# Weighted-sum phase: weight loads moved to the scalar queue, and the window accumulation placed one step later on the vector engine

A Trainium2 kernel in raw Bass, reviewed for correctness before it was run.

## The reference

~~~python
import numpy as np
import jax
import jax.numpy as jnp
def _softmax(x, axis=-1):
    return jax.nn.softmax(x, axis=axis)
def _gelu(x):
    return jax.nn.gelu(x, approximate=True)
def _silu(x):
    return jax.nn.silu(x)
def _sigmoid(x):
    return jax.nn.sigmoid(x)
def _layernorm(x, axis=-1, eps=1e-05):
    m = jnp.mean(x, axis=axis, keepdims=True)
    v = jnp.var(x, axis=axis, keepdims=True)
    return (x - m) / jnp.sqrt(v + eps)
def _scatter_add(tgt, idx, src, axis=0):
    return tgt.at[idx].add(src)
def _segment_sum(src, seg, n):
    return jax.ops.segment_sum(src, seg, n)
kernel_name = 'mk_gnn_preln_d2_gnn_r8_749532'
def setup_inputs(seed: int=0):
    np.random.seed(seed)
    _w = jnp.asarray
    def _rec_inputs():
        import jax
        import jax.numpy as jnp
        _gk = jax.random.key(seed)
        x = -0.0006008 + 1.001 * jax.random.normal(jax.random.fold_in(_gk, 1), (6250, 128), jnp.float32)
        _s = jax.random.randint(jax.random.fold_in(_gk, 2), (100000,), 0, 6250, jnp.int32)
        _d = jax.random.randint(jax.random.fold_in(_gk, 3), (100000,), 0, 6250, jnp.int32)
        _loop = jnp.arange(6250, dtype=jnp.int32)
        src = jnp.concatenate([_s, _d, _loop])
        dst = jnp.concatenate([_d, _s, _loop])
        _o = jnp.argsort(dst, stable=True)
        src = src[_o]
        dst = dst[_o]
        edge_attr_128 = -0.000128692 + 0.999872 * jax.random.normal(jax.random.fold_in(_gk, 11), (206250, 128), jnp.float32)
        edge_type_4 = jax.random.randint(jax.random.fold_in(_gk, 13), (206250,), 0, 4, jnp.int32)
        return (x, src, dst, edge_attr_128, edge_type_4)
    x, src, dst, edge_attr_128, edge_type_4 = _rec_inputs()
    def _L0_gnn_setup():
        import jax, jax.numpy as jnp
        import numpy as np
        N = 2500
        DEG = 16
        E = N * DEG
        DIM = 128
        H = 8
        HD = DIM // H
        HE = 8
        SCALE = HD ** (-0.5)
        key = jax.random.key(seed)
        ks = jax.random.split(key, 10)
        s = 0.05
        x = jax.random.normal(ks[0], (N, DIM), jnp.float32)
        edges = jax.random.normal(ks[1], (E, DIM), jnp.float32)
        src = jnp.repeat(jnp.arange(N, dtype=jnp.int32), DEG)
        off = jnp.tile(jnp.arange(1, DEG + 1, dtype=jnp.int32), N)
        dst = (src + off) % N
        edge_index = jnp.stack([src, dst], axis=0)
        Wq = jax.random.normal(ks[2], (DIM, DIM), jnp.float32) * s
        Wk = jax.random.normal(ks[3], (DIM, DIM), jnp.float32) * s
        Wv = jax.random.normal(ks[4], (DIM, HE * HD), jnp.float32) * s
        Wek = jax.random.normal(ks[5], (DIM, DIM), jnp.float32) * s
        Wev = jax.random.normal(ks[6], (DIM, HE * HD), jnp.float32) * s
        Wexp = jax.random.normal(ks[7], (H, HE), jnp.float32) * s
        Wout = jax.random.normal(ks[8], (HE * HD, DIM), jnp.float32) * s
        bout = jnp.zeros((DIM,), jnp.float32)
        return {'x': x, 'edges': edges, 'edge_index': edge_index, 'Wq': Wq, 'Wk': Wk, 'Wv': Wv, 'Wek': Wek, 'Wev': Wev, 'Wexp': Wexp, 'Wout': Wout, 'bout': bout}
    _L0_gnn_all = _L0_gnn_setup()
    _L0_gnn_in = {k: v for k, v in _L0_gnn_all.items() if k in ('Wq', 'Wk', 'Wv', 'Wek', 'Wev', 'Wexp', 'Wout', 'bout')}
    del _L0_gnn_all
    def _L1_gnn_setup():
        import jax, jax.numpy as jnp
        import numpy as np
        N_NODES = 12500
        N_EDGES = 75000
        N_REL = 4
        N_HEADS = 4
        DIM = 128
        HEAD_DIM = DIM // N_HEADS
        NEG_SLOPE = 0.2
        key = jax.random.key(seed)
        k1, k2, k3, k4, k5 = jax.random.split(key, 5)
        x = jax.random.normal(k1, (N_NODES, DIM), dtype=jnp.float32)
        edge_index = jax.random.randint(k2, (2, N_EDGES), 0, N_NODES, dtype=jnp.int64)
        edge_types = jax.random.randint(k3, (N_EDGES,), 0, N_REL, dtype=jnp.int64)
        W = jax.random.normal(k4, (N_REL, DIM, DIM), dtype=jnp.float32) * (1.0 / np.sqrt(DIM))
        attn = jax.random.normal(k5, (N_REL, N_HEADS, 2 * HEAD_DIM), dtype=jnp.float32) * 0.1
        return {'x': x, 'edge_index': edge_index, 'edge_types': edge_types, 'W': W, 'attn': attn}
    _L1_gnn_all = _L1_gnn_setup()
    _L1_gnn_in = {k: v for k, v in _L1_gnn_all.items() if k in ('W', 'attn')}
    del _L1_gnn_all
    return {'x': x, 'src': src, 'dst': dst, 'edge_attr_128': edge_attr_128, 'edge_type_4': edge_type_4, 'L0_gnn_Wq': _L0_gnn_in['Wq'], 'L0_gnn_Wk': _L0_gnn_in['Wk'], 'L0_gnn_Wv': _L0_gnn_in['Wv'], 'L0_gnn_Wek': _L0_gnn_in['Wek'], 'L0_gnn_Wev': _L0_gnn_in['Wev'], 'L0_gnn_Wexp': _L0_gnn_in['Wexp'], 'L0_gnn_Wout': _L0_gnn_in['Wout'], 'L0_gnn_bout': _L0_gnn_in['bout'], 'L1_gnn_W': _L1_gnn_in['W'], 'L1_gnn_attn': _L1_gnn_in['attn']}
def reference(x, src, dst, edge_attr_128, edge_type_4, L0_gnn_Wq, L0_gnn_Wk, L0_gnn_Wv, L0_gnn_Wek, L0_gnn_Wev, L0_gnn_Wexp, L0_gnn_Wout, L0_gnn_bout, L1_gnn_W, L1_gnn_attn):
    import jax
    import jax.numpy as jnp
    def _L0_gnn_ref(x, edges, edge_index, Wq, Wk, Wv, Wek, Wev, Wexp, Wout, bout):
        import jax, jax.numpy as jnp
        import numpy as np
        N = 2500
        DEG = 16
        E = N * DEG
        DIM = 128
        H = 8
        HD = DIM // H
        HE = 8
        SCALE = HD ** (-0.5)
        n = x.shape[0]
        src, dst = (edge_index[0], edge_index[1])
        qg = (x @ Wq)[src].reshape(-1, H, HD)
        kg = ((x @ Wk)[dst] * SCALE + edges @ Wek * SCALE).reshape(-1, H, HD)
        scores = jnp.einsum('ehd,ehd->eh', qg, kg)
        scores = scores @ Wexp
        seg_max = jax.ops.segment_max(scores, src, num_segments=n)
        exps = jnp.exp(scores - seg_max[src])
        denom = jax.ops.segment_sum(exps, src, num_segments=n)
        a = exps / denom[src]
        v_e = ((x @ Wv)[dst] + edges @ Wev).reshape(-1, HE, HD)
        agg = jax.ops.segment_sum(a[:, :, None] * v_e, src, num_segments=n)
        self_m = (src == dst).astype(x.dtype)
        self_c = jax.ops.segment_sum(v_e * self_m[:, None, None], src, num_segments=n)
        out = (self_c - agg).reshape(n, HE * HD)
        return out @ Wout + bout
    def _L1_gnn_ref(x, edge_index, edge_types, W, attn):
        import jax, jax.numpy as jnp
        import numpy as np
        N_NODES = 12500
        N_EDGES = 75000
        N_REL = 4
        N_HEADS = 4
        DIM = 128
        HEAD_DIM = DIM // N_HEADS
        NEG_SLOPE = 0.2
        N = x.shape[0]
        R, H, twoD = attn.shape
        D = twoD // 2
        E = edge_types.shape[0]
        x_rel = jnp.einsum('ni,rio->rno', x, W).reshape(R, N, H, D)
        src, dst = (edge_index[0], edge_index[1])
        src_feat = x_rel[edge_types, src]
        dst_feat = x_rel[edge_types, dst]
        a = attn[edge_types]
        cat = jnp.concatenate([src_feat, dst_feat], axis=-1)
        alpha = jnp.sum(cat * a, axis=-1)
        alpha = jnp.where(alpha > 0, alpha, NEG_SLOPE * alpha)
        seg = edge_types * N + dst
        S = R * N
        m = jax.ops.segment_max(alpha, seg, num_segments=S)
        alpha_exp = jnp.exp(alpha - m[seg])
        denom = jax.ops.segment_sum(alpha_exp, seg, num_segments=S)
        w = alpha_exp / denom[seg]
        msg = (src_feat * w[..., None]).reshape(E, H * D)
        out = jax.ops.segment_sum(msg, dst, num_segments=N)
        return out
    edge_index = jnp.stack([src, dst])
    h = jnp.maximum(_layernorm(x, axis=-1), 0.0)
    x = x + _L0_gnn_ref(h, edge_attr_128, edge_index, L0_gnn_Wq, L0_gnn_Wk, L0_gnn_Wv, L0_gnn_Wek, L0_gnn_Wev, L0_gnn_Wexp, L0_gnn_Wout, L0_gnn_bout)
    h = jnp.maximum(_layernorm(x, axis=-1), 0.0)
    x = x + _L1_gnn_ref(h, edge_index, edge_type_4, L1_gnn_W, L1_gnn_attn)
    return x
_drawn_inputs = setup_inputs
def setup_inputs(seed=0):
    import zlib
    import numpy as np
    out = dict(_drawn_inputs(seed))
    spreads = {'L0_gnn_bout': (0.0, 0.1)}
    factors = {'L0_gnn_Wq': 8.0, 'L0_gnn_Wk': 8.0, 'L0_gnn_Wek': 8.0, 'L0_gnn_Wexp': 8.0}
    for name, (base, spread) in spreads.items():
        noise = np.random.default_rng([zlib.crc32(name.encode()), seed]).standard_normal(out[name].shape)
        drawn = base * np.exp(spread * noise) if base else spread * noise
        out[name] = jnp.asarray(drawn.astype(out[name].dtype))
    for name, factor in factors.items():
        out[name] = (out[name] * factor).astype(out[name].dtype)
    return out
~~~

## The kernel before

This version passed the check below.

Parts that the change does not touch are left out, as marked.

~~~python
from contextlib import ExitStack
import concourse.bass as bass
from concourse import mybir
F32 = mybir.dt.float32
BF16 = mybir.dt.bfloat16
I32 = mybir.dt.int32
ALU = mybir.AluOpType
ACT = mybir.ActivationFunctionType
AX_X = mybir.AxisListType.X
P = 128
SLOTS = 6
DEEP = 9
WIDE = 12
BANKS = 3
TILES = 4
GROUP = TILES * P
LOW = -3.0e38
NOWHERE = 4.0e6
SRC1, LO1, DST, HI2, KEY1, DLO1, TYPE, SEG2 = range(8)
SPOT2 = HI2
TAGS = 8
def pipelined(engine, count, stages, slots=SLOTS, start=0, newest_last=False):
# ... lines 23 to 47 left out
def gnn_kernel(nc, x, src, dst, edge_attr, edge_type, Wq, Wk, Wv, Wek, Wev, Wexp, Wout, bout, W_rel, attn, out):
    N, D = x.shape
    E = src.shape[0]
# ... lines 51 to 53 left out
    SCALE = float(D // H0) ** -0.5
    EPS = 1e-5
    SLOPE = 0.2
    WINDOWS = -(-N // P)
    LAST = N - (WINDOWS - 1) * P
    COLS = -(-E // (P * TILES)) * TILES
    TAIL = E - (P - 1) * COLS
    IN_GROUPS = COLS // TILES
    FULL = TAIL // TILES
    GROUPS = (E + WINDOWS * (GROUP - 1)) // GROUP
    NPOS = GROUPS * GROUP
    RUN = NPOS // P
    KV = 2 * D
    PAY = D + TAGS
    SROW = HE + TAGS
    FEAT = D + H1
    YROW = FEAT + 4
    ZROW = H1 + 4
    KEYS2 = WINDOWS * R
    assert HE == 8 and R == 4 and H1 == 4 and D == P and YROW == PAY
    kv_table = nc.dram_tensor("kv_table", [WINDOWS * P, KV], F32).ap()
    by_src = nc.dram_tensor("by_src", [NPOS + WINDOWS * GROUP, PAY], F32).ap()
    values = nc.dram_tensor("values", [NPOS, D], F32).ap()
    scores = nc.dram_tensor("scores", [NPOS, SROW], F32).ap()
    by_dst = nc.dram_tensor("by_dst", [NPOS + WINDOWS * GROUP, YROW], F32).ap()
    alphas = nc.dram_tensor("alphas", [NPOS, ZROW], F32).ap()
    names = [0]
    def sb(stack, shape, dtype=F32):
        names[0] += 1
        return stack.enter_context(nc.sbuf_tensor(f"sb{names[0]}", list(shape), dtype))
    def ps(stack, shape, dtype=F32):
        names[0] += 1
        return stack.enter_context(nc.psum_tensor(f"ps{names[0]}", list(shape), dtype))
    spent = []
    def sem(name):
        names[0] += 1
        spent.append(nc.alloc_semaphore(f"{name}_{names[0]}"))
# ... lines 91 to 95 left out
    def gpsimd_dma_sem(name):
        names[0] += 1
        return nc.alloc_semaphore(f"{name}_{names[0]}")
# ... lines 99 to 111 left out
    base2 = sb(whole, [P, KEYS2])
    window1 = sb(whole, [1, GROUPS], I32)
    window2 = sb(whole, [1, GROUPS], I32)
    clear1 = sb(whole, [1, 2 * WINDOWS], I32)
    clear2 = sb(whole, [1, 2 * WINDOWS], I32)
# ... lines 117 to 155 left out
    with ExitStack() as st:
# ... lines 157 to 162 left out
        with nc.Block() as block:
# ... lines 164 to 176 left out
            def _(dve):
# ... lines 178 to 186 left out
                dve.wait_ge(loaded, 6 * 16)
                v.tensor_scalar(col(SRC1), s, 1.0, None, ALU.add)
                v.tensor_copy(col(DST), d)
                v.tensor_copy(col(TYPE), t)
                then(v.tensor_scalar(part[:, :], s, P - 1, None, ALU.bitwise_and))
                then(v.tensor_scalar(col(LO1), part[:, :], 1.0, None, ALU.add))
                then(v.tensor_scalar(part[:, :], s, 7, None, ALU.arith_shift_right))
                then(v.tensor_scalar(hi1[:, :], part[:, :], 1.0, None, ALU.add))
                v.scalar_tensor_tensor(col(KEY1), col(TYPE), float(P), col(LO1), ALU.mult, ALU.add)
                then(v.tensor_scalar(part[:, :], d, P - 1, None, ALU.bitwise_and))
                then(v.tensor_scalar(col(DLO1), part[:, :], 1.0, None, ALU.add))
                then(v.tensor_scalar(part[:, :], d, 7, None, ALU.arith_shift_right))
                then(v.tensor_scalar(scratch[:, :], part[:, :], float(R), 1.0, ALU.mult, ALU.add))
                then(v.tensor_tensor(col(HI2), scratch[:, :], col(TYPE), ALU.add))
                then(v.tensor_scalar(scratch[:, :], d, float(R), 1.0, ALU.mult, ALU.add))
                then(v.tensor_tensor(col(SEG2), scratch[:, :], col(TYPE), ALU.add))
    def layernorm_relu_input(hn):
        with ExitStack() as st:
# ... lines 205 to 208 left out
            step = sem("step")
            summed = sem("summed")
            rooted = sem("rooted")
            over = stat[:, :].unsqueeze(2).to_broadcast([P, WINDOWS, D])
            with nc.Block() as block:
                @block.vector
                def _(dve):
# ... lines 216 to 222 left out
                    then(v.tensor_reduce(stat[:, :], x_sb[:, :, :], AX_X, ALU.add))
                    then(v.tensor_scalar(stat[:, :], stat[:, :], 1.0 / D, None, ALU.mult))
                    then(v.tensor_tensor(hn[:, :, :], x_sb[:, :, :], over, ALU.subtract))
                    then(v.tensor_tensor(square[:, :, :], hn[:, :, :], hn[:, :, :], ALU.mult))
                    v.tensor_reduce(spread[:, :], square[:, :, :], AX_X, ALU.add).then_inc(summed, 1)
                    dve.wait_ge(rooted, 1)
                    then(v.reciprocal(stat[:, :], spread[:, :]))
                    v.tensor_tensor(hn[:, :, :], hn[:, :, :], over, ALU.mult)
                @block.scalar
                def _(act):
                    act.wait_ge(summed, 1)
                    nc.scalar.activation(spread[:, :], spread[:, :], ACT.Sqrt, bias=eps[:, 0:1],
                                         scale=1.0 / D).then_inc(rooted, 1)
# ... lines 236 to 350 left out
    with ExitStack() as st:
# ... lines 352 to 357 left out
        zero_w = sb(st, [P, WINDOWS])
        group_no = sb(st, [1, GROUPS])
        window_f = [sb(st, [1, GROUPS]) for _ in range(2)]
        ps_total = ps(st, [P, 512])
        ps_before = ps(st, [P, 512])
        numbered = sem("numbered")
        summed = sem("summed")
        used = sem("used")
        step = sem("step")
        sorts = ((count_src, WINDOWS, 1, base1, window1, clear1), (count_dst, KEYS2, R, base2, window2, clear2))
        with nc.Block() as block:
            @block.gpsimd
            def _(pool):
                pool.iota(group_no[:, :], pattern=[[1, GROUPS]], base=0, channel_multiplier=0,
                          allow_small_or_imprecise_dtypes=True).then_inc(numbered, 1)
            @block.tensor
            def _(pe):
                for n, (count, keys, _, _, _, _) in enumerate(sorts):
                    wait(pe, used, n)
                    nc.tensor.matmul(ps_total[:, 0:keys], ones[:, :], count[:, :], start=True, stop=True)
                    nc.tensor.matmul(ps_before[:, 0:keys], before[:, :], count[:, :], start=True,
                                     stop=True).then_inc(summed, 1)
            @block.vector
            def _(dve):
# ... lines 382 to 389 left out
                for n, (_, keys, per, base, window, clear) in enumerate(sorts):
                    dve.wait_ge(summed, n + 1)
                    then(v.tensor_copy(total[:, 0:keys], ps_total[:, 0:keys]))
                    by_window = total[:, 0:keys].rearrange("p (w k) -> p w k", k=per)
                    then(v.tensor_reduce(edges_of[:, :], by_window, AX_X, ALU.add))
                    then(v.tensor_scalar(whole_groups[:, :], edges_of[:, :], float(GROUP - 1), None, ALU.add))
                    then(v.tensor_scalar(whole_groups[:, :], whole_groups[:, :], GROUP.bit_length() - 1, None,
                                         ALU.arith_shift_right))
                    then(v.tensor_copy(groups_of[:, :], whole_groups[:, :]))
                    then(v.tensor_tensor_scan(groups_upto[:, :], groups_of[:, :], zero_w[:, :], 0.0, ALU.add, ALU.add))
                    offset = column[:, 0:keys].rearrange("p (w k) -> p w k", k=per)
                    then(v.tensor_tensor(offset[:, :, 0], groups_upto[:, :], groups_of[:, :], ALU.subtract))
                    then(v.tensor_scalar(offset[:, :, 0], offset[:, :, 0], float(GROUP), None, ALU.mult))
                    for k in range(1, per):
                        then(v.tensor_tensor(offset[:, :, k], offset[:, :, k - 1], by_window[:, :, k - 1], ALU.add))
                    then(v.tensor_tensor(base[:, :], column[:, 0:keys], ps_before[:, 0:keys], ALU.add))
                    v.tensor_scalar(clear[:, 0:WINDOWS], groups_upto[0:1, :], 1.0, 0.0, ALU.subtract, ALU.max)
                    v.tensor_scalar(clear[:, WINDOWS:2 * WINDOWS], group_no[:, 0:WINDOWS],
                                    groups_upto[0:1, WINDOWS - 1:WINDOWS], None, ALU.add)
                    then(v.memset(window_f[0][:, :], 0.0))
                    for w in range(WINDOWS - 1):
# ... lines 411 to 418 left out
    PARTS = 48
# ... lines 420 to 439 left out
    def clear_groups(engine, groups, which, part, cleared):
        with engine.Fori(part * WINDOWS, (part + 1) * WINDOWS) as i:
            g = engine.value_load(which[0:1, bass.ds(i, 1)], min_val=0, max_val=GROUPS + WINDOWS - 1)
            engine.dma_start(groups[bass.ds(g, 1), :, :].rearrange("a p c -> (a p) c"), zeros[:, :]).then_inc(cleared, 16)
    by_src_g = by_src.rearrange("(g p j) c -> g p (j c)", p=P, j=TILES)
# ... lines 445 to 461 left out
    HALF = TILES // 2
    BANK = HALF * (KEYS2 + WINDOWS)
# ... lines 464 to 466 left out
    with ExitStack() as st:
# ... lines 468 to 502 left out
        with nc.Block() as block:
# ... lines 504 to 507 left out
            def _(pool):
                def scatter(i, slot, turn):
# ... lines 510 to 512 left out
                    for j in range(TILES):
                        pool.indirect_dma_start(
                            by_src[:, :], bass.IndirectOffsetOnAxis(ap=index[:, slot, j:j + 1], axis=0),
                            rows[:, slot, j, :], None, bounds_check=NPOS - 1,
                            oob_is_err=False).then_inc(scattered[slot], 16)
                pipelined(pool, IN_GROUPS, [scatter])
# ... lines 519 to 521 left out
            def _(act):
# ... lines 523 to 530 left out
                def copies(i, slot, turn):
# ... lines 532 to 535 left out
                    a.activation(table[:, slot % BANKS, :, :], ps_table[:, :, 0:BANK], ACT.Copy).then_inc(table_copied, 1)
                pipelined(act, IN_GROUPS, [tag, None, copies])
            @block.tensor
            def _(pe):
# ... lines 540 to 581 left out
                def grow_and_spread(i, slot, turn):
                    turn_and_grow(i, slot, turn)
                    spread(i, slot, turn)
                pipelined(pe, IN_GROUPS, [grow_and_spread, None, look_up], newest_last=True)
            @block.vector
            def _(dve):
# ... lines 588 to 626 left out
                def keep_positions(i, slot, turn):
                    dve.wait_ge(spot_ready, i + 1)
                    v.tensor_scalar(rows[:, slot, :, D + SPOT2], spot[:, slot, 1, :], 1.0, None, ALU.add)
                    v.tensor_tensor(index[:, slot, :], spot[:, slot, 0, :], nowhere[:, slot, :],
                                    ALU.add).then_inc(index_ready, 1)
# ... lines 632 to 636 left out
    with ExitStack() as st:
# ... lines 638 to 674 left out
        with nc.Block() as block:
            @block.sync
            def _(sp):
                sp.dma_start(w_e[:, 0, :], Wek).then_inc(weights, 16)
                sp.dma_start(w_e[:, 1, :], Wev).then_inc(weights, 16)
                for h in range(H0):
                    width = D // H0
                    sp.dma_start(w_exp[h * width:(h + 1) * width, :],
                                 Wexp[h:h + 1, :].to_broadcast([width, HE])).then_inc(weights, 16)
                def load(i, slot, turn):
                    wait(sp, edge_turned, i - DEEP + 1)
                    wait(sp, source_ready, i - DEEP + 1)
                    wait(sp, tags_copied, i - DEEP + 1)
                    sp.dma_start(rows[:, slot, :, :].rearrange("p j c -> p (j c)"),
                                 by_src_g[bass.ds(i, 1), :, :].rearrange("a p c -> (a p) c")
                                 ).then_inc(loaded[slot], 16)
                pipelined(sp, GROUPS, [load], DEEP)
            @block.gpsimd
            def _(pool):
                def fetch(i, slot, turn):
# ... lines 695 to 698 left out
                    for j in range(TILES):
                        pool.indirect_dma_start(
                            kv[:, slot, j, :], None, kv_table[:, :],
                            bass.IndirectOffsetOnAxis(ap=target[:, slot, j:j + 1], axis=0)).then_inc(fetched[slot], 16)
                pipelined(pool, GROUPS, [fetch], DEEP)
            @block.scalar
            def _(act):
# ... lines 706 to 726 left out
                def store(i, slot, turn):
# ... lines 728 to 732 left out
                    act.dma_start(scores_g[bass.ds(i, 1), :, :].rearrange("a p c -> (a p) c"),
                                 scored[:, slot, :, :].rearrange("p j c -> p (j c)")).then_inc(stored[slot], 16)
                pipelined(act, GROUPS, [early, None, None, copy_edges, None, late, keep_scores, store], DEEP)
                for s in range(DEEP):
                    act.wait_ge(stored[s], 32 * len(range(s, GROUPS, DEEP)))
            @block.vector
            def _(dve):
                v = nc.vector
                def choose(i, slot, turn):
                    dve.wait_ge(pick_spread, i + 1)
                    wait(dve, q_fetched, i - BANKS + 1)
                    v.tensor_scalar(pick[:, slot % BANKS, :], ps_pick[:, :], row1[:, 0:1], None,
                                    ALU.is_equal).then_inc(pick_ready, 1)
                def combine(i, slot, turn):
# ... lines 747 to 752 left out
                    v.tensor_tensor(product[:, slot % BANKS, :, :], kv[:, slot, :, 0:D], ps_q[:, :, :],
                                    ALU.mult).then_inc(product_ready, 1)
                pipelined(dve, GROUPS, [choose, combine], DEEP)
            @block.tensor
            def _(pe):
# ... lines 758 to 791 left out
                def score(i, slot, turn):
# ... lines 793 to 797 left out
                    last.then_inc(score_ready, 1)
                pipelined(pe, GROUPS, [turn_edges, project, turn_product, score], DEEP)
    tables0.close()
    def segment_softmax(table, width, heads, seg, self_minus, beside=None):
        in_runs = table.rearrange("(p t) c -> p t c", p=P)
        flat = table.rearrange("(p t) c -> p (t c)", p=P)
# ... lines 804 to 906 left out
                    dve.wait_ge(loaded, 3 * 16)
                    segs = data[:, :, seg]
                    v.tensor_tensor(same_f[:, 0:1], segs[:, 0:1], seg_before[:, :], ALU.is_equal)
                    v.tensor_tensor(same_f[:, 1:RUN], segs[:, 1:RUN], segs[:, 0:RUN - 1], ALU.is_equal)
                    v.tensor_tensor(same_b[:, RUN - 1:RUN], segs[:, RUN - 1:RUN], seg_behind[:, :], ALU.is_equal)
                    then(v.tensor_tensor(same_b[:, 0:RUN - 1], segs[:, 0:RUN - 1], segs[:, 1:RUN], ALU.is_equal))
                    v.tensor_scalar(low_f[:, :], same_f[:, :], 1.0, -LOW, ALU.subtract, ALU.mult)
                    v.tensor_scalar(low_b[:, :], same_b[:, :], 1.0, -LOW, ALU.subtract, ALU.mult)
                    v.tensor_reduce(through[:, 2:3], same_f[:, :], AX_X, ALU.min)
                    then(v.tensor_reduce(through[:, 3:4], same_b[:, :], AX_X, ALU.min))
                    then(v.tensor_scalar(through[:, 0:2], through[:, 2:4], 1.0, -LOW, ALU.subtract, ALU.mult))
                    def scans(n, h, flags, start, op, first, second):
                        v.tensor_tensor_scan(fwd[h % 2][:, :], flags[0][:, :], data[:, :, h], first, op[0], op[1])
                        return v.tensor_tensor_scan(bwd[h % 3 * n][:, ::-1], flags[1][:, ::-1], data[:, ::-1, h], second,
                                                    op[0], op[1])
                    def invert(h):
                        dve.wait_ge(total_ready, h + 1)
                        v.reciprocal(bwd[h % 3][:, :], fwd[h % 2][:, :]).then_inc(inverse_ready, 1)
                    for n, (flags, start, op) in enumerate((
                            ((low_f, low_b), LOW, (ALU.add, ALU.max)),
                            ((same_f, same_b), 0.0, (ALU.mult, ALU.add)))):
                        if n == 1:
                            dve.wait_ge(shifted, heads)
                        for h in range(heads):
                            if n == 1:
                                dve.wait_ge(exponent, h + 1)
                            then(scans(n, h, flags, start, op, start, start))
                            v.tensor_copy(ends[:, 0, h:h + 1], fwd[h % 2][:, RUN - 1:RUN])
                            then(v.tensor_copy(ends[:, 1, h:h + 1], bwd[h % 3 * n][:, 0:1]))
                        v.tensor_copy(ends[:, 2, :], through[:, 2 * n:2 * n + 1].to_broadcast([P, heads]))
                        v.tensor_copy(ends[:, 3, :], through[:, 2 * n + 1:2 * n + 2].to_broadcast([P, heads])
                                      ).then_inc(ends_ready, 1)
                        dve.wait_ge(ends_turned, n + 1)
                        then(v.tensor_copy(ends_t[:, :, :], ps_ends[:, :, :]))
                        v.tensor_tensor_scan(chain[:, 0, :], ends_t[:, 2, :], ends_t[:, 0, :], start, op[0], op[1])
                        v.tensor_tensor_scan(chain[:, 1, ::-1], ends_t[:, 3, ::-1], ends_t[:, 1, ::-1], start,
                                             op[0], op[1])
                        then(v.memset(carry_t[:, :, :], start))
                        v.tensor_copy(carry_t[:, 0, 1:P], chain[:, 0, 0:P - 1])
                        v.tensor_copy(carry_t[:, 1, 0:P - 1], chain[:, 1, 1:P]).then_inc(carry_ready, 1)
                        dve.wait_ge(carry_turned, n + 1)
                        then(v.tensor_copy(carry[:, :, :], ps_carry[:, :, :]))
                        if n == 1 and self_minus:
                            v.scalar_tensor_tensor(data[:, :, HE + DST], data[:, :, HE + DST], 1.0,
                                                   data[:, :, HE + SRC1], ALU.add,
                                                   ALU.is_equal).then_inc(self_ready, 1)
                        for h in range(heads):
                            if n == 0:
                                wait(dve, shifted, h - 1)
                                wait(dve, peak_ready, h)
                                then(scans(n, h, flags, start, op, carry[:, 0, h:h + 1], carry[:, 1, h:h + 1]))
                                v.tensor_tensor(fwd[h % 2][:, :], fwd[h % 2][:, :], bwd[0][:, :],
                                                ALU.max).then_inc(peak_ready, 1)
                            else:
                                wait(dve, inverse_ready, h - 1)
                                wait(dve, weights_ready, h - 2)
                                scans(n, h, flags, start, op, carry[:, 0, h:h + 1],
                                      carry[:, 1, h:h + 1]).then_inc(scanned, 1)
                                if h >= 1:
                                    invert(h - 1)
                    invert(heads - 1)
    def weighted_sums(total, value_groups, weight_groups, width, heads, lo, window):
        with ExitStack() as st:
            value = sb(st, [P, WIDE, TILES, D])
            weight = sb(st, [P, WIDE, TILES * width])
            pick = sb(st, [P, SLOTS, TILES, P])
            ps_sum = [ps(st, [P, 512]) for _ in range(BANKS)]
            loaded = [sem(f"loaded{s}") for s in range(WIDE)]
            weights_loaded = [sem(f"weights_loaded{s}") for s in range(WIDE // 2)]
            weighted = sem("weighted")
            pick_ready = sem("pick_ready")
            summed = sem("summed")
            added = sem("added")
            cleared = sem("cleared")
            with nc.Block() as block:
                @block.sync
                def _(sp):
                    def load(i, slot, turn):
                        wait(sp, summed, i - WIDE + 1)
                        sp.dma_start(value[:, slot, :, :], value_groups(i)).then_inc(loaded[slot], 16)
                        if slot % 2 == 0:
                            pair = 1 if isinstance(i, int) and i == GROUPS - 1 else 2
                            wait(sp, summed, i - WIDE + 2)
                            sp.dma_start(weight[:, slot:slot + pair, :],
                                         weight_groups[bass.ds(i, pair), :, :].rearrange("a p c -> p a c")
                                         ).then_inc(weights_loaded[slot // 2], 16)
                    pipelined(sp, GROUPS, [load], WIDE)
                @block.gpsimd
                def _(pool):
                    def weigh(i, slot, turn):
                        pool.wait_ge(loaded[slot], 16 * (turn + 1))
                        pool.wait_ge(weights_loaded[slot // 2], 16 * (turn + 1))
                        by_head = value[:, slot, :, :].rearrange("p j (h d) -> p j h d", h=heads)
                        pool.tensor_tensor(by_head, by_head,
                                           weight[:, slot, :].rearrange("p (j c) -> p j c", j=TILES)[:, :, 0:heads].unsqueeze(3)
                                           .to_broadcast([P, TILES, heads, D // heads]), ALU.mult).then_inc(weighted, 1)
                    pipelined(pool, GROUPS, [weigh], WIDE)
                @block.vector
                def _(dve):
                    v = nc.vector
                    v.memset(total[:, :, :], 0.0).then_inc(cleared, 1)
                    dve.wait_ge(cleared, 1)
                    def choose(i, slot, turn):
                        dve.wait_ge(weights_loaded[slot // 2], 16 * (turn + 1))
                        wait(dve, summed, i - SLOTS + 1)
                        v.tensor_tensor(pick[:, slot % SLOTS, :, :],
                                        weight[:, slot, :].rearrange("p (j c) -> p j c", j=TILES)[:, :, lo:lo + 1]
                                        .to_broadcast([P, TILES, P]),
                                        count1[:, :].unsqueeze(1).to_broadcast([P, TILES, P]),
                                        ALU.is_equal).then_inc(pick_ready, 1)
                    def add(i, slot, turn):
                        w = window_of(dve, window, i)
                        dve.wait_ge(summed, i + 1)
                        wait(dve, added, i)
                        here = total[:, bass.ds(w, 1), :].rearrange("p a d -> p (a d)")
                        v.tensor_tensor(here, here, ps_sum[slot % BANKS][:, 0:D], ALU.add).then_inc(added, 1)
                    pipelined(dve, GROUPS, [choose, add], WIDE)
                @block.tensor
                def _(pe):
                    def add_up(i, slot, turn):
                        pe.wait_ge(weighted, i + 1)
                        pe.wait_ge(pick_ready, i + 1)
                        wait(pe, added, i - BANKS + 1)
                        for j in range(TILES):
                            last = nc.tensor.matmul(ps_sum[slot % BANKS][:, 0:D], pick[:, slot % SLOTS, j, :], value[:, slot, j, :],
                                                    start=(j == 0), stop=(j == TILES - 1))
                        last.then_inc(summed, 1)
                    pipelined(pe, GROUPS, [add_up], WIDE)
    fresh_semaphores()
    cleared_dst = sem("cleared_dst")
    def clear_by_dst(act):
        for part in range(2):
            clear_groups(act, by_dst_g, clear2, part, cleared_dst)
        act.wait_ge(cleared_dst, 2 * WINDOWS * 16)
    segment_softmax(scores, SROW, HE, HE + SRC1, True, clear_by_dst)
    tables1 = ExitStack()
    features = sb(tables1, [P, WINDOWS, R, FEAT])
    dst_score = sb(tables1, [P, WINDOWS, R * H1])
    with ExitStack() as sums:
        total = sb(sums, [P, WINDOWS, D])
        def values_of(i):
            return values_g[bass.ds(i, 1), :, :, :].rearrange("a p j c -> (a p) j c")
        weighted_sums(total, values_of, scores_g, SROW, HE, HE + LO1, window1)
        with ExitStack() as st:
            w_out = sb(st, [P, D])
            b_out = sb(st, [1, D])
            rows = sb(st, [P, SLOTS, D])
            rows_t = sb(st, [P, SLOTS, P])
            ps_t = [ps(st, [P, 512]) for _ in range(BANKS)]
            ps_out = [ps(st, [P, 512]) for _ in range(BANKS)]
            weights = sem("weights")
            copied = sem("copied")
            turned = sem("turned")
            turned_copied = sem("turned_copied")
            projected = sem("projected")
            added = sem("added")
            with nc.Block() as block:
                @block.sync
                def _(sp):
                    sp.dma_start(w_out[:, :], Wout).then_inc(weights, 16)
                    sp.dma_start(b_out[:, :], bout.rearrange("(a d) -> a d", a=1)).then_inc(weights, 16)
                @block.scalar
                def _(act):
                    def copy_rows(i, slot, turn):
                        wait(act, turned, i - SLOTS + 1)
                        nc.scalar.activation(rows[:, slot, :], total[:, bass.ds(i, 1), :].rearrange("p a d -> p (a d)"),
                                             ACT.Copy).then_inc(copied, 1)
                    def copy_turned(i, slot, turn):
                        act.wait_ge(turned, i + 1)
                        wait(act, projected, i - SLOTS + 1)
                        nc.scalar.activation(rows_t[:, slot, :], ps_t[slot % BANKS][:, 0:P], ACT.Copy).then_inc(turned_copied, 1)
                    pipelined(act, WINDOWS, [copy_rows, copy_turned])
                @block.tensor
                def _(pe):
                    pe.wait_ge(weights, 32)
                    def turn_rows(i, slot, turn):
                        pe.wait_ge(copied, i + 1)
                        wait(pe, turned_copied, i - BANKS + 1)
                        nc.tensor.transpose(ps_t[slot % BANKS][:, 0:P], rows[:, slot, :], ident[:, :]).then_inc(turned, 1)
                    def project(i, slot, turn):
                        pe.wait_ge(turned_copied, i + 1)
                        wait(pe, added, i - BANKS + 1)
                        nc.tensor.matmul(ps_out[slot % BANKS][:, 0:D], rows_t[:, slot, :], w_out[:, :], start=True, stop=False)
                        nc.tensor.matmul(ps_out[slot % BANKS][:, 0:D], ones[0:1, :], b_out[:, :], start=False,
                                         stop=True).then_inc(projected, 1)
                    pipelined(pe, WINDOWS, [turn_rows, project])
                @block.vector
                def _(dve):
                    def add(i, slot, turn):
                        dve.wait_ge(projected, i + 1)
                        here = x_sb[:, bass.ds(i, 1), :].rearrange("p a d -> p (a d)")
                        nc.vector.tensor_tensor(here, here, ps_out[slot % BANKS][:, 0:D], ALU.add).then_inc(added, 1)
                    pipelined(dve, WINDOWS, [add])
    with ExitStack() as st:
        hn = sb(st, [P, WINDOWS, D])
        layernorm_relu_input(hn)
        w_all = sb(st, [P, R, D])
# ... lines 1104 to 1173 left out
    with ExitStack() as st:
# ... lines 1175 to 1193 left out
        with nc.Block() as block:
            @block.sync
            def _(sp):
                def load(i, slot, turn):
                    wait(sp, tags_kept, i - SLOTS + 1)
                    wait(sp, index_ready, i - SLOTS + 1)
                    wait(sp, sources_spread, i - SLOTS + 1)
                    sp.dma_start(tag_rows[:, slot, :, :].rearrange("p j c -> p (j c)"),
                                 scores_g[bass.ds(i, 1), :, :].rearrange("a p c -> (a p) c")).then_inc(loaded[slot], 16)
                pipelined(sp, GROUPS, [load], SLOTS)
            @block.gpsimd
            def _(pool):
                def scatter(i, slot, turn):
# ... lines 1207 to 1209 left out
                    for j in range(TILES):
                        pool.indirect_dma_start(
                            by_dst[:, :], bass.IndirectOffsetOnAxis(ap=index[:, slot, j:j + 1], axis=0),
                            rows[:, slot, j, :], None, bounds_check=NPOS - 1,
                            oob_is_err=False).then_inc(scattered[slot], 16)
                pipelined(pool, GROUPS, [scatter])
                for s in range(SLOTS):
                    pool.wait_ge(scattered[s], 64 * len(range(s, GROUPS, SLOTS)))
            @block.tensor
            def _(pe):
# ... lines 1220 to 1227 left out
                def fetch(i, slot, turn):
# ... lines 1229 to 1237 left out
                    last.then_inc(feat_ready, 1)
                pipelined(pe, GROUPS, [spread, None, fetch])
            @block.scalar
            def _(act):
# ... lines 1242 to 1250 left out
                def keep_features(i, slot, turn):
                    act.wait_ge(feat_ready, i + 1)
                    nc.scalar.activation(rows[:, slot, :, 0:FEAT], ps_feat[slot % 2][:, :, 0:FEAT],
                                         ACT.Copy).then_inc(feat_kept, 1)
                pipelined(act, GROUPS, [keep_tags, None, keep_features])
            @block.vector
            def _(dve):
                v = nc.vector
                def choose(i, slot, turn):
                    dve.wait_ge(sources_copied, i + 1)
                    wait(dve, feat_ready, i - 1)
                    for t in range(R):
                        last = v.tensor_scalar(pick[:, slot % 2, t, :], sources[:, slot % BANKS, :], row1[:, t:t + 1],
                                               None, ALU.is_equal)
                    last.then_inc(pick_ready, 1)
                    spot = tag_rows[:, slot, :, HE + SPOT2]
# ... lines 1267 to 1269 left out
                    v.scalar_tensor_tensor(index[:, slot, :], spot, -1.0, nowhere[:, slot, :], ALU.add,
                                           ALU.add).then_inc(index_ready, 1)
                pipelined(dve, GROUPS, [choose])
    by_dst_rows = by_dst.rearrange("(g p j) c -> g p j c", p=P, j=TILES)
    alphas_g = alphas.rearrange("(g p j) c -> g p (j c)", p=P, j=TILES)
    Y_DLO1, Y_TYPE, Y_SEG = 1, 2, 3
    with ExitStack() as st:
# ... lines 1277 to 1300 left out
        with nc.Block() as block:
            @block.sync
            def _(sp):
                def load(i, slot, turn):
                    wait(sp, result_ready, i - DEEP + 1)
                    wait(sp, tags_kept, i - DEEP + 1)
                    sp.dma_start(rows[:, slot, :, :],
                                 by_dst_rows[bass.ds(i, 1), :, :, D:YROW].rearrange("a p j c -> (a p) j c")
                                 ).then_inc(loaded[slot], 16)
                pipelined(sp, GROUPS, [load], DEEP)
            @block.scalar
            def _(act):
# ... lines 1313 to 1320 left out
                def store(i, slot, turn):
                    act.wait_ge(result_ready, i + 1)
                    act.wait_ge(tags_kept, i + 1)
                    act.dma_start(alphas_g[bass.ds(i, 1), :, :].rearrange("a p c -> (a p) c"),
                                 result[:, slot, :, :].rearrange("p j c -> p (j c)")).then_inc(stored[slot], 16)
                pipelined(act, GROUPS, [keep_tags] + [None] * 6 + [store], DEEP)
                for s in range(DEEP):
                    act.wait_ge(stored[s], 16 * len(range(s, GROUPS, DEEP)))
            @block.tensor
            def _(pe):
# ... lines 1331 to 1338 left out
                def fetch(i, slot, turn):
# ... lines 1340 to 1346 left out
                    last.then_inc(dst_ready, 1)
                pipelined(pe, GROUPS, [spread, None, fetch], DEEP)
            @block.vector
            def _(dve):
                v = nc.vector
                whole_score = dst_score[:, :, :].rearrange("p w (r h) -> p w r h", r=R)
                for s, rest in enumerate((whole_score, left[0][:, :, :, :], left[1][:, :, :, :])):
                    v.tensor_copy(parts[:, :, :, s, :], rest).then_inc(parted, 1)
                    dve.wait_ge(parted, 2 * s + 1)
                    if s < 2:
                        v.tensor_tensor(left[s][:, :, :, :], rest, parts[:, :, :, s, :],
                                        ALU.subtract).then_inc(parted, 1)
                        dve.wait_ge(parted, 2 * s + 2)
                def choose(i, slot, turn):
                    dve.wait_ge(pick_spread, i + 1)
                    wait(dve, dst_ready, i - DEEP + 1)
                    v.tensor_tensor(type_hot[:, slot, :, :],
                                    rows[:, slot, :, H1 + Y_TYPE:H1 + Y_TYPE + 1].to_broadcast([P, TILES, R]),
                                    count0[:, :].unsqueeze(1).to_broadcast([P, TILES, R]), ALU.is_equal)
                    v.tensor_scalar(pick[:, slot, :], ps_pick[slot % BANKS][:, :], row1[:, 0:1], None,
                                    ALU.is_equal).then_inc(pick_ready, 1)
                def of_type(i, slot, turn):
# ... lines 1369 to 1382 left out
                def leaky(i, slot, turn):
                    dve.wait_ge(both_ready, i + 1)
                    wait(dve, stored[slot], 16 * turn)
                    v.scalar_tensor_tensor(result[:, slot, :, 0:H1], both[:, slot, :, :], SLOPE, both[:, slot, :, :],
                                           ALU.mult, ALU.max).then_inc(result_ready, 1)
                pipelined(dve, GROUPS, [choose, None, of_type, over_types, with_source, leaky], DEEP)
    tables1.close()
    fresh_semaphores()
# ... lines 1391 to 1410 left out
_INS = ["x", "src", "dst", "edge_attr_128", "edge_type_4", "L0_gnn_Wq", "L0_gnn_Wk", "L0_gnn_Wv", "L0_gnn_Wek",
        "L0_gnn_Wev", "L0_gnn_Wexp", "L0_gnn_Wout", "L0_gnn_bout", "L1_gnn_W", "L1_gnn_attn"]
def kernel(**inputs):
# ... lines 1414 to 1419 left out
    for name in _INS:
        a = _np.ascontiguousarray(inputs[name])
        arrays[f"in_{name}"] = a
        args.append(nc.dram_tensor(f"in_{name}", a.shape, _mybir.dt.from_np(a.dtype), kind="ExternalInput").ap())
    shape = inputs["x"].shape
    args.append(nc.dram_tensor("out", shape, _mybir.dt.float32, kind="ExternalOutput").ap())
# ... lines 1426 to 1429 left out
~~~

## The change

`weighted_sums` streams groups of value rows and softmax weights, scales the values on GpSimd, sums them per node on the tensor engine, and adds each group to its window's total on the vector engine. The change issues the paired weight loads from the otherwise idle scalar engine, so the sync engine issues only value loads and neither stream waits behind the other. It also puts an empty stage between `choose` and `add`, so the vector engine builds later selection masks before it has to wait for a group's matmuls.

~~~diff
--- before.py
+++ after.py
@@ -983,15 +983,19 @@
                 def _(sp):
                     def load(i, slot, turn):
                         wait(sp, summed, i - WIDE + 1)
                         sp.dma_start(value[:, slot, :, :], value_groups(i)).then_inc(loaded[slot], 16)
+                    pipelined(sp, GROUPS, [load], WIDE)
+                @block.scalar
+                def _(act):
+                    def load_weights(i, slot, turn):
                         if slot % 2 == 0:
                             pair = 1 if isinstance(i, int) and i == GROUPS - 1 else 2
-                            wait(sp, summed, i - WIDE + 2)
-                            sp.dma_start(weight[:, slot:slot + pair, :],
-                                         weight_groups[bass.ds(i, pair), :, :].rearrange("a p c -> p a c")
-                                         ).then_inc(weights_loaded[slot // 2], 16)
-                    pipelined(sp, GROUPS, [load], WIDE)
+                            wait(act, summed, i - WIDE + 2)
+                            act.dma_start(weight[:, slot:slot + pair, :],
+                                          weight_groups[bass.ds(i, pair), :, :].rearrange("a p c -> p a c")
+                                          ).then_inc(weights_loaded[slot // 2], 16)
+                    pipelined(act, GROUPS, [load_weights], WIDE)
                 @block.gpsimd
                 def _(pool):
                     def weigh(i, slot, turn):
                         pool.wait_ge(loaded[slot], 16 * (turn + 1))
@@ -1019,9 +1023,9 @@
                         dve.wait_ge(summed, i + 1)
                         wait(dve, added, i)
                         here = total[:, bass.ds(w, 1), :].rearrange("p a d -> p (a d)")
                         v.tensor_tensor(here, here, ps_sum[slot % BANKS][:, 0:D], ALU.add).then_inc(added, 1)
-                    pipelined(dve, GROUPS, [choose, add], WIDE)
+                    pipelined(dve, GROUPS, [choose, None, add], WIDE)
                 @block.tensor
                 def _(pe):
                     def add_up(i, slot, turn):
                         pe.wait_ge(weighted, i + 1)
~~~

## The check

The check is the build for the chip, then a run in the instruction-level simulator with its race detector on. The run must end, and the outputs must be finite and agree with the reference within bounds. The ways it can end:

A. it passes
B. a data race: two accesses to the same memory (SBUF, PSUM or DRAM) that nothing orders, a PSUM bank conflict among them
C. a semaphore race: a wait that different increments can meet, or an increment or clear that is not ordered with a wait and can change what the wait sees
D. deadlock or hang: instructions wait on each other for ever, whether the build finds the cycle, the simulator stops, or the run times out
E. NaN or inf turns up in an output or on the way
F. wrong values: finite, but they differ from the reference by more than the check allows
G. a read of memory that was never written or still holds another tile's data, or an access out of bounds
H. the build refuses the kernel: no space, an operand or instruction that the hardware rules do not allow, or a check of the builder such as low-precision accumulation
I. the chip stops the program with an error

## The review, before the run

The sizes are N = 6250 and E = 206250. WINDOWS is therefore 49, and GROUPS is (206250 + 49·511)//512 = 451. WIDE is 12, SLOTS is 6 and BANKS is 3. The last group, 450, is 37·12 + 6.

**`weight` buffer, now written from the scalar queue.** This is the riskiest part, because any ordering that came from sharing the sync queue is gone.
- The load at even group i overwrites the slots of groups i−12 and i−11.
- `wait(act, summed, i - WIDE + 2)` asks for summed ≥ i−10, so `add_up(i-11)` has finished.
- That `add_up` waited on `weighted` (GpSimd's read of the weights) and on `pick_ready` (the vector engine's read of column `lo`). Both readers are thus ordered before the new DMA, and nothing relied on the sync queue.

**`value` buffer.** The sync engine keeps `wait(sp, summed, i - WIDE + 1)`. That covers `add_up(i-12)`, the last reader of the slot, and through it GpSimd's in-place multiply. The removed, stronger wait was not needed here.

**`weights_loaded`.** There are six semaphores, each raised by 16 per turn and only from the scalar queue. Both consumers wait for `16 * (turn + 1)`. The next increment on one of them is issued only after `summed` proves that the previous one was consumed, so two loads never fill one count. `loaded` stays on the sync queue alone.

**Last pair.** Group 450 falls on slot 6, which is even, so `pair` is 1 if `i` is an integer there. 451 is not a multiple of 12, and the removed sync-side code went through `pipelined` with the same count, slot number and stage depth. Groups 448 and 449 form a full pair at slot 4. There is no read past the end of `scores_g` or `alphas_g`, and every load is consumed before the block ends.

**Block boundaries.** The scalar engine had no code in this block before. The preceding block writes the weights to DRAM, and the old SBUF tiles are reused here. The old code already had the next block's scalar `copy_rows` read `total` with no explicit wait on this block's vector engine. The block boundary must therefore order an engine that took no part behind the vector engine's work, so the scalar engine's first loads are likely ordered too. `clear_by_dst` waits for all 98 of its DMAs.

**The later `add`.** With the newest stage first, the vector order is choose(i), add(i−2).
- `add_up(i)` needs choose(i) and added ≥ i−2, which is add(i−3). The vector engine issues add(i−3) right after choose(i−1), before choose(i).
- add(i−2) needs `add_up(i-2)`, which needs choose(i−2) and add(i−5), both earlier.
- choose(i) needs summed ≥ i−5 and its weights. The weights need at most summed ≥ i−10. There is no cycle.
- At the start, choose(0), choose(1), choose(2) and add(0) run. `add_up(0)` to `add_up(2)` need no add, and `add_up(3)` waits for add(0).

**PSUM banks.** WIDE is a multiple of BANKS, so the bank is i mod 3. While add(i−2) reads its bank, the tensor engine may fill those of i−1 and i. `add_up(i+1)` returns to the bank being read but waits for added ≥ i−1, which is add(i−2). No two engines share a bank.

**`pick`.** Slot i mod 6 is reused under `wait(dve, summed, i - SLOTS + 1)`, which means `add_up(i-6)` is finished.

**`total`.** `wait(dve, added, i)` still serializes the read-modify-write. The window index is taken for the add's own `i`.

**Helper use.** `None` stages and scalar-engine DMAs with `bass.ds(i, ...)` inside `pipelined` loops appear elsewhere in the passing kernel. Odd slots only leave an empty step. Shapes, dtypes, arithmetic and accumulation order are unchanged.

The place that deserves the least trust is the unseen body of `pipelined`. If its peeled range depended on stage depth in an unusual way, the vector stages could be misplaced. Deeper lists with `None` already pass at 9 slots, so a depth of 2 at 12 slots should hold.

Chances: A 93%, B 2%, C 1%, D 1.5%, E 0.3%, F 0.7%, G 0.5%, H 0.8%, I 0.2%.

Forecast: A

## The result

The version passed the check.

## Which parts matter

Each of these was run through the same check:

- the change without its part at lines 987 to 993 (from `if slot % 2 == 0:`) of the kernel before: passed the check
- the change without its part at lines 1023 to 1023 (from `pipelined(dve, GROUPS, [choose, add], WIDE)`) of the kernel before: passed the check

## Why

The check passed with both parts. It also passed with either part left out, so this check finds no fault in either part, alone or together. The reasons below come from the printed code; the slips named were not run.

**`weight` slots.** The scalar queue now writes them, while GpSimd and the vector engine read them. The even load for group i overwrites the slots of groups i−12 and i−11. `wait(act, summed, i - WIDE + 2)` asks for `summed` ≥ i−10, which means that `add_up(i-11)` has finished.

That `add_up` ran behind `pe.wait_ge(weighted, i + 1)` and `pe.wait_ge(pick_ready, i + 1)` for its own group. Both readers of the old weights were therefore done. The chain from reader to tensor engine to scalar engine never passes through the sync queue, so moving the DMA cuts nothing.

Had the moved wait kept the value load's `+ 1`, it would prove only `add_up(i-12)`. The second half of the pair could then overwrite weights that `weigh(i-11)` was still reading, which is a data race.

**`weights_loaded`.** Every increment on the six semaphores comes from the scalar queue. The next load on one of them is issued only after the earlier pair was consumed, so a count of `16 * (turn + 1)` cannot be filled by two loads in flight. The Trainium skill's page "DMA: Bandwidth & Descriptors" warns of exactly that mixing.

**The value stream.** In the old code the weight wait stood behind the value load of the same trip and asked for i−10. The next value load asks for (i+1)−11, the same number. Removing the weight wait from the sync queue leaves the value loads with all the order they need.

**The last pair.** There are 451 groups, and group 450 lands on slot 6, which is even. The line `pair = 1 if isinstance(i, int) and i == GROUPS - 1 else 2` moved unchanged. A fixed pair of 2 would have read one group past the end of the table.

**The later `add`.** With `choose` placed before `add` in each vector trip, add(i−3) is the last add before choose(i). The tightest need of choose(i) is `wait(dve, summed, i - SLOTS + 1)`, which is `add_up(i-6)`. That in turn waits for add(i−9) through `wait(pe, added, i - BANKS + 1)`. The needed add is six trips older than the last one issued.

By the same count, eight empty stages would hang. In the vector program choose(9) would stand before add(0). Choose(9) would wait for `add_up(3)`, and `add_up(3)` for add(0).

**PSUM and `total`.** WIDE is 12, a multiple of 3, so the bank is i mod 3. `add_up(i+1)` returns to the bank of group i−2 only once `added` ≥ i−1, which is add(i−2) itself. `wait(dve, added, i)` keeps the read-modify-write of `total` in sequence, and the order of the sums is unchanged.

**Not settled.** The bodies of `pipelined`, `wait` and `window_of` are left out above. The order within a vector trip and the peeling of the last groups are read from their use. The order between blocks, on which the first scalar-queue load depends, rests on the clean run and not on a printed line. No run shows whether the change is faster.

## On a chip

The pass does not show real DMA timing or any gain. The Trainium skill's page "DMA: Bandwidth & Descriptors" says that DMAs from the sync and scalar queues run on the same 16 engines, so splitting them saves only issue time. No chip run is shown; on the code, the order between the streams rests on semaphores and not on a shared queue.

## The review in hindsight

The forecast of A was right. The step that decided it was following `summed` ≥ i−10 back through `add_up(i-11)` to both readers of the weights, which showed that the order never depended on the sync queue. The cycle check on the delayed `add` was also worked with numbers, down to the first trips.

One phrase needs care. The review calls the wait removed from the sync queue "stronger". It stood after the value load of its trip and asked for i−10, and the next value load asks for the same count. Its count was one higher than that of the value wait in the same trip, as the review says, but it added nothing to the value stream, and the conclusion stands.

The review named `pipelined` as the place of least trust. That was fair, since its body is left out above, and the passing runs show no fault from these two uses.

## What to carry to other kernels

When a DMA moves to another engine's queue, follow each buffer it overwrites from the last reader through semaphores to the new issuer. Any link that rested on the old queue's order needs a semaphore before the move; here no link did. Check the writer of the DMA's source, and the first loads after a block boundary, in the same way. When one transfer fills two slots, its wait must cover the last readers of both slots; here the groups finish in order, so the younger one sets the count. When a pipeline stage is delayed, count how many trips older the needed result is than the last one issued before the wait.
